# A change to a kernel

A Trainium2 kernel in raw Bass. Each change is traced through the code before it is run; then its result is given, and at the end why.

## The inputs

From the reference program:

~~~python
kernel_name = 'mk_seq_postln_d2_jaxref_r4_7f6b8a'
~~~

The reference program's inputs, by name, type and shape:

~~~text
L0_attn_x: float32 [2, 1024, 512]
L0_attn_wq: float32 [512, 512]
L0_attn_wk: float32 [512, 512]
L0_attn_wv: float32 [512, 512]
L0_attn_wo: float32 [512, 512]
L0_attn_lambda_q1: float32 [16]
L0_attn_lambda_k1: float32 [16]
L0_attn_lambda_q2: float32 [16]
L0_attn_lambda_k2: float32 [16]
L0_attn_subln_w: float32 [32]
L0_ffn_gate_w: int32 [2048, 512]
L0_ffn_gate_scale: float32 [2048]
L0_ffn_up_w: int32 [2048, 512]
L0_ffn_up_scale: float32 [2048]
L0_ffn_down_w: int32 [512, 2048]
L0_ffn_down_scale: float32 [512]
L1_attn_Wq: float32 [512, 512]
L1_attn_Wk: float32 [128, 512]
L1_attn_Wv: float32 [128, 512]
L1_attn_Wo: float32 [512, 512]
L1_attn_lambda_q1: float32 [16]
L1_attn_lambda_k1: float32 [16]
L1_attn_lambda_q2: float32 [16]
L1_attn_lambda_k2: float32 [16]
L1_attn_ln_w: float32 [32]
L1_ffn_weight: float32 [512, 512]
L1_ffn_scale_weight: float32 [512]
L1_ffn_bias: float32 [512]
~~~

## The kernel

This version passes the check below. Parts that the changes do not touch are left out, as marked.

~~~python
import math
from contextlib import ExitStack
import concourse.bass as bass
from concourse import mybir
F32 = mybir.dt.float32
BF16 = mybir.dt.bfloat16
I32 = mybir.dt.int32
F32R = mybir.dt.float32r
ALU = mybir.AluOpType
ACT = mybir.ActivationFunctionType
AX = mybir.AxisListType
ds = bass.ds
P = 128
B, T, D = 2, 1024, 512
TOK = B * T
KD = D // P
CH = 512
NCH = TOK // CH
NT = TOK // P
HD = 16
VD = 2 * HD
NH = D // VD
KV_HEADS = 4
PARTS = 2
# ... lines 25 to 28 left out
SROWS = len(Q_PART) * HD
FROWS = SROWS + 2
HALF = P // 2
STACK_LOADS = 2 * (len(Q_PART) + len(K_PART))
KT = T // P
QC = T // CH
QPC = CH // P
HEADS = B * NH
SBUF_ALIGN = 32
GT = 2
GROUPS = FT // GT
GROUP_BUFFERS = 2
H_SIZE = GROUP_BUFFERS * GT * CH
WRITTEN_OUT = 6
GW = KD * GT * P
EPS = 1e-5
LAMBDA_INIT = 0.8 - 0.6 * math.exp(-0.3 * 12)
# ... lines 46 to 56 stand in the diff
class Layer:
    def __init__(self, name, k_dims, v_dims, causal, pattern, first_pairs, copied_after):
        self.name, self.k_dims, self.v_dims, self.causal = name, k_dims, v_dims, causal
        self.k_heads = 2 if k_dims == D else 1
        self.q_tiles, self.k_tiles = D // P, k_dims // P
        self.units = NCH * (self.q_tiles + self.k_tiles)
        tiles = list(range(self.q_tiles + self.k_tiles))
        early = [0, self.q_tiles] + [m for m in tiles if m not in (0, self.q_tiles)]
        self.tile = [(c, m) for c in range(NCH) for m in (early if c else tiles)]
        self.steps = [(qc, kt, max(0, kt - QPC * qc) * P if causal else 0)
                      for qc in range(QC) for kt in range(QPC * (qc + 1) if causal else KT)]
        self.pairs = []
        for qt in range(KT):
            keys = (qt + 1) * P if causal else T
            for kc in range(-(-keys // CH)):
                self.pairs.append((qt, kc, min(CH, keys - kc * CH), causal and kc == qt // QPC))
        self.masking = [u for u, x in enumerate(self.pairs) if x[3]]
        self.qc_last = [max(s for s, x in enumerate(self.steps) if x[0] == qc) for qc in range(QC)]
        self.pattern, self.first_pairs, self.copied_after = pattern, first_pairs, copied_after
        self.items = self.projections() + self.heads()
        later = [x[1] for x in self.items[self.items.index(("shift", 0)):] if x[0] == "unit"]
        self.shift_store = later[1] if len(later) > 1 else None
        self.filled_at, self.bank_at = {}, {}
        bank = fills = 0
        for item in self.items:
            if item[0] == "pair":
                self.bank_at["maxima", *item[1:], 0], self.bank_at["maxima", *item[1:], 1] = bank, bank + 1
                fills += 1
                self.filled_at["maxima", *item[1:], 0] = self.filled_at["maxima", *item[1:], 1] = fills
                bank += 2
            elif item[0] in ("maxima", "shift", "turn"):
                fills += 1
                self.bank_at[item], self.filled_at[item] = bank, fills
                bank += 1
    def projections(self):
        MT = self.q_tiles + self.k_tiles
# ... lines 93 to 100 stand in the diff
            out.append(item)
            if shift_at == i:
                out.append(("shift", 0))
            while i >= start and at * (len(work) - start) < self.first_pairs * (i + 1 - start):
                out.append(("pair", *divmod(at, len(self.pairs))))
                at += 1
                if at == len(self.pairs):
                    shift_at = i + 1
        return out
    def heads(self):
        S, U = len(self.steps), len(self.pairs)
        done = {"score": [SUM_LAG] * 2, "maxima": [self.first_pairs] * 2, "sum": 0, "shift": 1}
        out, turns = [("score", *divmod(i, S), sub) for i in range(SUM_LAG) for sub in range(2)], []
        def take(name, size, sub):
            at = done[name][sub]
            done[name][sub] += 1
            if at < HEADS * size:
                out.append((name, *divmod(at, size), sub))
        for _ in range(HEADS):
            for what in self.pattern:
                if what in "SUV":
                    for _ in range(2 if what == "S" else 1):
                        take("score", S, 0 if done["score"][0] == done["score"][1] else 1)
                elif what in "PQR":
                    for sub in {"P": (0, 1), "Q": (0,), "R": (1,)}[what]:
                        take("maxima", U, sub)
                elif what == "X" and done["shift"] < HEADS:
                    out.append(("shift", done["shift"]))
                    done["shift"] += 1
                elif what == "T" and turns:
                    out.append(("turn", *turns.pop(0)))
                elif what == "W":
                    n, s = divmod(done["sum"], S)
                    out.append(("sum", n, s))
                    done["sum"] += 1
                    if s in self.qc_last:
                        turns.append((n, self.qc_last.index(s)))
        return out + [("turn", *t) for t in turns]
    def masked_before(self, n, u):
        at = self.masking.index(u)
        return (n, self.masking[at - 1]) if at else (n - 1, self.masking[-1])
    def v_column(self, n):
        tile = (n // NH) * KT
        col = (n % NH) * VD if self.v_dims == D else ((n % NH) // (NH // KV_HEADS)) * VD
# ... lines 145 to 154 stand in the diff
        self.offset = -(-nc.sbuf_base // SBUF_ALIGN) * SBUF_ALIGN
        self.whole = ctx.enter_context(nc.sbuf_tensor(name, [P, size], F32))
    def taken_by(self, user, shape, dtype, at=0):
        return self.nc.alloc_sbuf_tensor_at(f"{self.name}_{user}", shape, dtype, offset=self.offset + 4 * at)
class Split:
    def __init__(self, hi, lo):
        self.hi, self.lo = hi, lo
    def __getitem__(self, at):
        return Split(self.hi[at], self.lo[at])
def product(pe, out, terms, start=True, stop=True):
    passes = [x for lhs, rhs in terms for x in ((lhs.hi, rhs.hi), (lhs.hi, rhs.lo), (lhs.lo, rhs.hi))]
    for i, (lhs, rhs) in enumerate(passes):
        last = pe.matmul(out, lhs, rhs, start=start and i == 0, stop=stop and i == len(passes) - 1)
    return last
def wait_from_first(engine, semaphore, count):
    if not isinstance(count, int) or count > 0:
        engine.wait_ge(semaphore, count)
def attention_phase(nc, L, xT, q_parts_d, k_parts_d, v_sb, attn_area, w_first, neg_lambda, C, early_q, early_k, loads, w_d=None,
                    x_stage=None, xT_d=None):
    S, U, KH, MT = len(L.steps), len(L.pairs), L.k_heads, L.q_tiles + L.k_tiles
    PAIRS = HEADS // 2
    widths = [D, L.k_dims, L.v_dims]
    first_load = xT_d is not None
    attn = attn_area.whole
    with ExitStack() as ctx:
        sb = lambda n, s, d: ctx.enter_context(nc.sbuf_tensor(f"{L.name}_{n}", s, d))
        ps = lambda n, s, d: ctx.enter_context(nc.psum_tensor(f"{L.name}_{n}", s, d))
        sem = lambda n: ctx.enter_context(nc.semaphore(f"{L.name}_{n}"))
# ... lines 183 to 189 stand in the diff
        part = [[sb(f"part{r}{i}", [P, CH], F32R) for i in range(PARTS)] for r in range(PART_BUFFERS)]
# ... lines 191 to 198 stand in the diff
        shift = sb("shift", [P, 2 * KT], F32)
        shift_rows = [sb(f"shift_rows{i}", [2 * KT, P], F32R) for i in range(2)]
        if L.causal:
# ... lines 202 to 209 stand in the diff
            w_in, x_in = [None, sem("w_in1"), sem("w_in2")], [None] + [sem(f"x_in{c}") for c in range(1, NCH)]
            pool_hi, pool_lo = sem("pool_hi"), sem("pool_lo")
        split_hi, split_lo = sem("split_hi"), sem("split_lo")
        qk_done, v_done, v_kept = sem("qk_done"), sem("v_done"), sem("v_kept")
        part_hi, part_lo = sem("part_hi"), sem("part_lo")
        stored = [sem(f"stored{r}") for r in range(PART_BUFFERS)]
        q_in = [sem(f"q_in{i}") for i in range(PAIR_RING + 1)]
        shift_in = sem("shift_in")
        ready = sem("ready")
        scored, exped, masked, summed, out_copied = (sem("scored"), sem("exped"), sem("masked"), sem("summed"),
                                                     sem("out_copied"))
        filled, freed = sem("filled"), sem("freed")
        shift_made, shift_copied = sem("shift_made"), sem("shift_copied")
        out_recip, out_kept = sem("out_recip"), sem("out_kept")
        loaded = sem("loaded")
        block = ctx.enter_context(nc.Block())
        jobs = [(staged[0][:, i, :], w[0][:, i, :], None) for i in range(KD)]
        if first_load:
            jobs += [(x_stage[:, i, 0:CH], xT[:, i, 0:CH], None) for i in range(KD)]
# ... lines 229 to 231 left out
        def slot(p):
            return 1 + (p - 1) % PAIR_RING if p else 0
# ... lines 234 to 236 left out
        def diagonal(s):
            qc, kt, _ = L.steps[s]
            return L.causal and kt >= QPC * qc
        def selected(n, s):
            return n * sum(diagonal(i) for i in range(S)) + sum(diagonal(i) for i in range(s + 1))
        @block.sync
        def _(sp):
            def load(p):
                i = slot(p)
# ... lines 246 to 248 left out
                elif p > PAIR_RING:
                    sp.wait_ge(scored, (p - PAIR_RING + 1) * 4 * S)
                else:
                    wait_stored(QC * MT)
                    sp.wait_ge(v_done, NT // B * ((i - 1) // 2 + 1))
                for sub in range(2):
                    for at in range(len(Q_PART)):
                        rows = slice(HALF * sub + at * HD, HALF * sub + (at + 1) * HD)
                        kept = slice(Q_PART[at] * HD, (Q_PART[at] + 1) * HD)
                        first = 4 * p + sub
                        sp.dma_start(q[i][rows, :, :].bitcast(F32), q_parts_d[first:first + 3:2, kept, :].rearrange("s r t -> r s t")
# ... lines 260 to 262 left out
                        sp.dma_start(k[i][rows, :, :].bitcast(F32), k_parts_d[heads, kept, :].rearrange("s r t -> r s t")
                                     ).then_inc(q_in[i], 16)
                    if p <= PAIR_RING:
                        for h in range(KH):
                            sp.dma_start(k[i][HALF * sub + SROWS:HALF * sub + FROWS, h, :].bitcast(F32),
                                         ones_rows[:, :].bitcast(F32)).then_inc(q_in[i], 16)
            def shift_row(n):
                sp.wait_ge(shift_copied, 2 * (n + 1))
                for sub in range(2):
                    for i in range(2):
                        row = HALF * sub + SROWS + i
                        sp.dma_start(q[slot(n // 2)][row:row + 1, n % 2, :].bitcast(F32),
                                     shift_rows[i][sub * KT:(sub + 1) * KT, :].bitcast(F32)).then_inc(shift_in, 16)
            def load_w(i):
                sp.dma_start(staged[i], w_d[i].rearrange("(k p) n -> p k n", p=P)).then_inc(w_in[i], 16)
            def load_x(c):
                cols = slice(c * CH, (c + 1) * CH)
                sp.dma_start(x_stage[:, :, cols], xT_d.rearrange("(k p) n -> p k n", p=P)[:, :, cols]
                             ).then_inc(x_in[c], 16)
            def store(u):
                c, m = L.tile[u]
                dst, mm, dims = (q_parts_d, m, D) if m < L.q_tiles else (k_parts_d, m - L.q_tiles, L.k_dims)
                first = (c // QC) * (dims // HD) + mm * (P // HD)
                sp.wait_ge(part_lo, u + 1)
                for i in range(PARTS):
                    sp.dma_start(dst[first:first + P // HD, i * HD:(i + 1) * HD, (c % QC) * CH:(c % QC + 1) * CH],
                                 part[u % PART_BUFFERS][i][:, :].bitcast(F32)).then_inc(stored[u % PART_BUFFERS], 16)
            def wait_stored(units):
                for r in range(PART_BUFFERS):
                    sp.wait_ge(stored[r], 16 * PARTS * len(range(r, units, PART_BUFFERS)))
# ... lines 293 to 297 left out
            for what, *at in L.items:
                if what == "unit":
# ... lines 300 to 304 left out
                elif what == "values" and at[0] in (NT // B - 1, NT // B + QPC - 1):
                    load(1 + at[0] // (NT // B))
                elif what == "score":
# ... lines 308 to 310 left out
            wait_stored(L.units)
            load(3)
            load(4)
            for n in range(1, HEADS):
# ... lines 315 to 317 left out
            sp.wait_ge(shift_in, 64 * HEADS)
        @block.gpsimd
        def _(pool):
            pool.memset(ones_rows[:, :].bitcast(F32), 1.0).then_inc(ready, 1)
            if L.causal:
                pool.memset(mask[:, :], 0.0).then_inc(mask_made, 1)
                pool.wait_ge(mask_made, 1)
                pool.affine_select(out=mask[:, CH - P:CH], in_=mask[:, CH - P:CH], compare_op=ALU.is_ge, fill=MASKED,
                                   base=0, pattern=[[-1, P]], channel_multiplier=1).then_inc(mask_made, 1)
            if first_load:
                for c in range(1, NCH):
                    pool.wait_ge(x_in[c], 16)
                    for i in range(KD):
                        at = (slice(None), i, slice(c * CH, (c + 1) * CH))
                        pool.tensor_copy(xT.hi[at], x_stage[at]).then_inc(pool_hi, 1)
                        pool.wait_ge(pool_hi, (c - 1) * KD + i + 1)
                        pool.tensor_tensor(xT.lo[at], x_stage[at], xT.hi[at], ALU.subtract).then_inc(pool_lo, 1)
            for n in range(HEADS):
                for s in range(S):
# ... lines 337 to 343 stand in the diff
                    pool.wait_ge(summed, 2 * S)
                    for dst, src in loads:
                        pool.dma_start(dst, src).then_inc(loaded, 16)
            pool.wait_ge(loaded, 16 * len(loads))
        @block.tensor
        def _(pe):
            def take_bank(item):
                if L.bank_at[item] >= RING:
                    pe.wait_ge(freed, L.bank_at[item] - RING + 1)
            def pair(n, u, subs=(0, 1)):
                qt, kc, keys, _ = L.pairs[u]
                i = slot(n // 2)
                if u == 0:
                    pe.wait_ge(q_in[i], pair_loaded(n // 2))
                for sub in subs:
                    take_bank(("maxima", n, u, max(subs)))
                    rows = slice(HALF * sub, HALF * sub + SROWS)
                    filling = pe.matmul(p_ring[:, L.bank_at["maxima", n, u, sub] % RING, 0:keys],
                                        q[i][rows, n % 2, qt * P:(qt + 1) * P],
                                        k[i][rows, L.k_head(n), kc * CH:kc * CH + keys], start=True, stop=True)
                filling.then_inc(filled, 1)
            def turn_shift(n):
                pe.wait_ge(shift_made, n + 1)
                take_bank(("shift", n))
                pe.matmul(p_ring[0:2 * KT, L.bank_at["shift", n] % RING, 0:P], shift[:, :], C.ident[:, :], start=True,
# ... lines 369 to 383 stand in the diff
                step = n * S + s
                first, final = kt == 0, s == L.qc_last[qc]
                if step == 0:
                    pe.wait_ge(v_kept, NT)
                if first and n + qc:
                    pe.wait_ge(out_copied, QC * n + qc)
# ... lines 390 to 396 stand in the diff
                    for i, lhs in enumerate((v, ones[:, :])):
                        r0 = (2 * sub + i) * VD
                        summing = pe.matmul(p_out[r0:r0 + VD, off:CH], lhs, prob[step % PRING][:, sub, off:CH],
                                            start=first, stop=final)
                summing.then_inc(summed, 1)
            def turn(n, qc):
                pe.wait_ge(out_copied, QC * n + qc + 1)
# ... lines 404 to 417 stand in the diff
                    pe.wait_ge(split_lo, qk_jobs)
                if first_load and c and m == 0:
# ... lines 420 to 435 stand in the diff
                if what == "unit":
                    unit(*at)
                elif what == "values":
                    values(*at)
                elif what == "pair":
                    pair(*at)
                elif what == "maxima":
                    pair(*at[:2], at[2:])
                elif what == "score":
                    score(*at)
                elif what == "sum":
                    sum_up(*at)
                elif what == "turn":
                    turn(*at)
                else:
                    turn_shift(*at)
        @block.scalar
# ... lines 453 to 470 stand in the diff
                    act.wait_ge(came, 16)
                act.activation(to.hi, src, ACT.Copy).then_inc(split_hi, 1)
            for what, *at in L.items:
                if what == "unit":
                    u = at[0]
# ... lines 476 to 497 stand in the diff
                qt, kc, keys, masking = L.pairs[u]
                if u == 0 and n >= 2:
                    dve.wait_ge(shift_made, n - 1)
                for sub in subs:
                    dve.wait_ge(filled, L.filled_at["maxima", n, u, sub])
                    to = maxima[:, n % 2, sub * KT + qt, kc:kc + 1]
                    scores = p_ring[:, L.bank_at["maxima", n, u, sub] % RING, 0:keys]
                    if masking:
                        if (n, u, sub) == (0, L.masking[0], 0):
                            dve.wait_ge(mask_made, 2)
                        before = (n, u) > (0, L.masking[0]) and L.masked_before(n, u)
                        if before:
                            dve.wait_ge(freed, L.bank_at["maxima", before[0], before[1], sub] + 1)
                        dve.tensor_tensor_reduce(masked_scores[sub][:, 0:keys], scores, mask[:, CH - keys:CH], 1.0, MASKED,
# ... lines 512 to 514 left out
            def make_shift(n):
                dve.wait_ge(freed, max(L.bank_at["maxima", n, U - 1, sub] for sub in range(2)) + 1)
                if n:
                    dve.wait_ge(filled, L.filled_at["shift", n - 1])
                dve.tensor_reduce(shift[:, :], maxima[:, n % 2, :, :], AX.X, ALU.max, negate=True).then_inc(shift_made, 1)
            def copy_shift(n):
                turned = p_ring[0:2 * KT, L.bank_at["shift", n] % RING, 0:P]
                dve.wait_ge(filled, L.filled_at["shift", n])
# ... lines 523 to 530 left out
            def keep(n, qc):
                kept, bank = QC * n + qc, L.bank_at["turn", n, qc]
                dve.wait_ge(filled, L.filled_at["turn", n, qc])
                cols = p_ring[:, bank % RING, :].rearrange("p (b s w) -> p b s w", b=QPC, s=2)
                if kept:
                    dve.wait_ge(out_kept, kept)
                dve.reciprocal(recip[:, :, :, 0], cols[:, :, :, VD]).then_inc(out_recip, 1)
                dve.wait_ge(out_recip, kept + 1)
                dve.tensor_tensor(half[:, :, :, :], cols[:, :, :, 0:VD], recip[:, :, :, :].to_broadcast([P, QPC, 2, VD]),
                                  ALU.mult).then_inc(freed, 1)
                dve.wait_ge(freed, bank + 1)
                tiles = attn[:, :].rearrange("p (t c) -> p t c", c=D)
                tile = (n // NH) * KT + qc * QPC
                to = tiles[:, tile:tile + QPC, (n % NH) * VD:(n % NH + 1) * VD]
                dve.scalar_tensor_tensor(
                    out=to, in0=half[:, :, 1, :], scalar=neg_lambda, in1=half[:, :, 0, :],
                    op0=ALU.mult, op1=ALU.add).then_inc(out_kept, 1)
            dve.memset(ones[:, :], 1.0).then_inc(ready, 1)
            dve.memset(maxima[:, :, :, :], -3e38).then_inc(ready, 1)
            dve.wait_ge(ready, 3)
            for i, (src, to, _) in enumerate(jobs):
                dve.wait_ge(split_hi, i + 1)
                dve.tensor_tensor(to.lo, src, to.hi, ALU.subtract).then_inc(split_lo, 1)
            for what, *at in L.items:
# ... lines 555 to 561 stand in the diff
                    if at[1] == U - 1:
                        make_shift(at[0])
                elif what == "maxima":
                    reduce(*at[:2], at[2:])
                    if at[1] == U - 1 and L.bank_at[what, *at] > L.bank_at[what, *at[:2], 1 - at[2]]:
                        make_shift(at[0])
                elif what == "shift":
                    copy_shift(*at)
                elif what == "turn":
                    keep(*at)
def tile_pipeline(engine, *stages, written_out=WRITTEN_OUT):
    def step(i, par, live=lambda t: True):
        for lag, f in stages:
            if live(i - lag):
                f(i - lag, (par - lag) % 2)
    for i in range(written_out):
        step(i, i % 2, lambda t: t >= 0)
    if written_out < NT:
        with engine.Fori(0, (NT - written_out) // 2, 1) as j:
            for par in range(2):
                step(2 * j + (written_out + par), par)
    for i in range(NT, NT + max(lag for lag, _ in stages)):
        step(i, i % 2, lambda t: t < NT)
def mix_phase(nc, name, attn, wo_area, norm_w, x, xT, C, loads, convert=None):
    with ExitStack() as ctx:
        sb = lambda n, s, d: ctx.enter_context(nc.sbuf_tensor(f"{name}_{n}", s, d))
        ps = lambda n, s, d: ctx.enter_context(nc.psum_tensor(f"{name}_{n}", s, d))
        sem = lambda n: ctx.enter_context(nc.semaphore(f"{name}_{n}"))
        wo_stage = wo_area.whole[:, :].rearrange("p (k n) -> p k n", k=KD)
        wo = Split(sb("wo_hi", [P, KD, D], F32R), wo_area.taken_by(f"{name}_wo_lo", [P, KD, D], F32R))
        square = sb("square", [P, D], F32)
# ... lines 593 to 595 left out
        normed = [sb(f"normed{i}", [P, D], F32) for i in range(2)]
# ... lines 597 to 602 left out
        p_nT = ps("p_nT", [P, 2, KD, P], F32)
        p_o = ps("p_o", [P, 2, D], F32)
        p_yT = ps("p_yT", [P, 2, KD, P], F32)
# ... lines 606 to 613 left out
        block = ctx.enter_context(nc.Block())
# ... lines 615 to 623 left out
        def _(dve):
            def invert(t, par):
# ... lines 626 to 630 left out
                dve.tensor_tensor(normed[par][:, :].rearrange("p (h w) -> p h w", w=VD),
                                  attn[:, ds(t * D, D)].rearrange("p (h w) -> p h w", w=VD),
                                  inv_rms[:, :].unsqueeze(2).to_broadcast([P, NH, VD]), ALU.mult).then_inc(scaled, 1)
# ... lines 634 to 649 left out
            def mean_squares(t, par):
                dve.wait_ge(squared, t + 1)
                wait_from_first(dve, rooted, t)
                dve.tensor_reduce(mean_sq[:, :], square[:, :].rearrange("p (h w) -> p h w", w=VD), AX.X,
# ... lines 654 to 673 left out
        def _(act):
            def root(t, par):
                act.wait_ge(summed, t + 1)
                wait_from_first(act, inverted, t)
                act.activation(rms[:, :], mean_sq[:, :], ACT.Sqrt, bias=C.eps[:, 0:1], scale=1.0 / VD
                               ).then_inc(rooted, 1)
            def deviation(t, par):
                act.wait_ge(stat2, t + 1)
                wait_from_first(act, rstd_done, t)
                act.activation(std[:, :], mv[:, 1:2], ACT.Sqrt, bias=C.eps[:, 0:1]).then_inc(std_done, 1)
            def turned_value(t, par):
                act.wait_ge(turned, t + 1)
                wait_from_first(act, projected, t - 1)
                act.activation(normed_T[par].hi[:, :, :], p_nT[:, par, :, :], ACT.Copy).then_inc(turned_hi, 1)
            def squares(t, par):
                wait_from_first(act, summed, t)
                act.activation(square[:, :], attn[:, ds(t * D, D)], ACT.Square).then_inc(squared, 1)
# ... lines 691 to 694 left out
            def y_value(t, par):
                act.wait_ge(y_turned, t + 1)
                act.activation(xT.hi[:, :, ds(t * P, P)], p_yT[:, par, :, :], ACT.Copy).then_inc(y_hi, 1)
            for k in range(KD):
                act.wait_ge(wo_scaled, k + 1)
                act.activation(wo.hi[:, k, :], wo_stage[:, k, :], ACT.Copy).then_inc(wo_hi, 1)
# ... lines 701 to 703 left out
        def _(pe):
            def turn(t, par):
                pe.wait_ge(scaled, t + 1)
                wait_from_first(pe, turned_lo, t - 1)
                for i in range(KD):
                    last = pe.transpose(p_nT[:, par, i, :], normed[par][:, i * P:(i + 1) * P], C.ident[:, :])
                last.then_inc(turned, 1)
            def project(t, par):
                pe.wait_ge(turned_lo, t + 1)
                wait_from_first(pe, added, t - 1)
                product(pe, p_o[:, par, :], [(normed_T[par][:, i, :], wo[:, i, :]) for i in range(KD)]
                        ).then_inc(projected, 1)
            def turn_y(t, par):
                pe.wait_ge(y_done, t + 1)
                wait_from_first(pe, y_lo, t - 1)
                for i in range(KD):
                    last = pe.transpose(p_yT[:, par, i, :], x[:, t, i * P:(i + 1) * P], C.ident[:, :])
                last.then_inc(y_turned, 1)
            pe.wait_ge(wo_lo, KD)
            tile_pipeline(pe, (3, project), (5, turn_y), (1, turn), written_out=NT)
def convert_weights(pool, area, done=None):
    for i in range(3):
        piece = area.whole[:, i * GW:(i + 1) * GW]
        converted = pool.tensor_scalar(piece, piece.bitcast(I32), 1.0, -ZERO_POINT, ALU.mult, ALU.add)
        if done is not None:
            converted.then_inc(done, 1)
# ... lines 730 to 734 left out
def ffn_phase(nc, weights, areas, d_scale, room, scales, x, xT, C, loads):
    name = "ffn"
    with ExitStack() as ctx:
        sb = lambda n, s, d: ctx.enter_context(nc.sbuf_tensor(f"{name}_{n}", s, d))
        ps = lambda n, s, d: ctx.enter_context(nc.psum_tensor(f"{name}_{n}", s, d))
        sem = lambda n: ctx.enter_context(nc.semaphore(f"{name}_{n}"))
        w = [Split(sb(f"w{i}_hi", [P, 3 * GW], F32R), area.taken_by("lo", [P, 3 * GW], F32R))
             for i, area in enumerate(areas)]
        stage = [area.whole[:, :].bitcast(I32) for area in areas]
        real = [area.whole[:, :] for area in areas]
        cut = lambda i, part, **sizes: Split(*(a[:, part * GW:(part + 1) * GW].rearrange("p (k n) -> p k n", **sizes)
                                               for a in (w[i].hi, w[i].lo)))
        wg, wu, wd = ([cut(i, part, k=k) for i in range(2)] for part, k in ((0, KD), (1, KD), (2, GT)))
        h_shape = [P, GROUP_BUFFERS, GT, CH]
        h = Split(room.taken_by("h_hi", h_shape, F32R), room.taken_by("h_lo", h_shape, F32R, H_SIZE))
        h_full = [sb(f"h{i}", [P, CH], F32) for i in range(2)]
        silu = [sb(f"silu{i}", [P, CH], F32) for i in range(2)]
# ... lines 752 to 755 left out
        p_g = ps("p_g", [P, 2, CH], F32)
        p_u = ps("p_u", [P, 2, CH], F32)
        p_d = ps("p_d", [P, QPC, D], F32)
# ... lines 759 to 766 left out
        block = ctx.enter_context(nc.Block())
# ... lines 768 to 794 left out
        def _(pe):
            def gate_up(n, c, par):
                for i in range(GT):
                    m = n * GT + i
                    at = slice(c * CH, (c + 1) * CH)
                    wait_from_first(pe, silu_done, m - 1)
                    product(pe, p_g[:, i % 2, :], [(wg[par][:, k, i * P:(i + 1) * P], xT[:, k, at]) for k in range(KD)]
                            ).then_inc(g_done, 1)
                    wait_from_first(pe, h_done, m - 1)
                    product(pe, p_u[:, i % 2, :], [(wu[par][:, k, i * P:(i + 1) * P], xT[:, k, at]) for k in range(KD)]
                            ).then_inc(u_done, 1)
            def down(n, c, par, banks):
                pe.wait_ge(h_lo, GT * n + GT)
                for t in range(QPC):
                    wait_from_first(pe, added, n * QPC + t + 1 - banks)
                    product(pe, p_d[:, t % banks, :],
                            [(h[:, c % 2, i, t * P:(t + 1) * P], wd[par][:, i, :]) for i in range(GT)]
                            ).then_inc(d_done, 1)
            def turn(c):
                for t in range(QPC):
# ... lines 815 to 817 left out
                    for i in range(KD):
                        last = pe.transpose(p_yT[:, t % 2, i, :], x[:, u, i * P:(i + 1) * P], C.ident[:, :])
                    last.then_inc(y_turned, 1)
            def group(g, par):
                pe.wait_ge(w_lo, 3 * g + 3)
                for c in range(NCH):
# ... lines 824 to 828 left out
                    if isinstance(g, int) and g and c >= 2:
                        turn(c - 2)
            over_groups(pe, group)
            down(GROUPS * NCH - 1, NCH - 1, 1, 2)
            turn(NCH - 2)
            turn(NCH - 1)
        @block.scalar
        def _(act):
            def gate_up(g, c, par):
                n = g * NCH + c
                for i in range(GT):
# ... lines 840 to 848 left out
                    act.activation(h.hi[:, c % 2, i, :], h_full[i % 2][:, :], ACT.Copy).then_inc(h_hi, 1)
            def prepare(g, par, i):
# ... lines 851 to 855 left out
                act.activation(w[par].hi[:, piece], real[par][:, piece], ACT.Copy).then_inc(w_hi, 1)
            def deviation(c):
                act.wait_ge(stat2, (c + 1) * QPC)
                wait_from_first(act, rstd_done, c)
                act.activation(std[:, :], mv[:, :, 1], ACT.Sqrt, bias=C.eps[:, 0:1]).then_inc(std_done, 1)
# ... lines 861 to 865 left out
            def y_value(c):
                for t in range(QPC):
                    u = c * QPC + t
                    act.wait_ge(y_turned, u + 1)
                    act.activation(xT.hi[:, :, u * P:(u + 1) * P], p_yT[:, t % 2, :, :], ACT.Copy).then_inc(y_hi, 1)
# ... lines 871 to 889 left out
        def _(dve):
# ... lines 891 to 935 left out
            def prepare(g, par, i):
# ... lines 937 to 940 left out
                if i == 2:
                    wait_from_first(dve, w_real, 3 * g)
                    for k in range(GT):
                        cols = slice(2 * GW + k * D, 2 * GW + (k + 1) * D)
# ... lines 945 to 968 left out
def linear_phase(nc, w_area, scale, bias, x, xT, out_d, C):
    name = "lin"
    BANKS = 4
    with ExitStack() as ctx:
        sb = lambda n, s, d: ctx.enter_context(nc.sbuf_tensor(f"{name}_{n}", s, d))
        ps = lambda n, s, d: ctx.enter_context(nc.psum_tensor(f"{name}_{n}", s, d))
        sem = lambda n: ctx.enter_context(nc.semaphore(f"{name}_{n}"))
        w_stage = w_area.whole[:, :].rearrange("p (k n) -> p k n", k=KD)
        w = Split(sb("w_hi", [P, KD, D], F32R), w_area.taken_by("lin_w_lo", [P, KD, D], F32R))
# ... lines 978 to 981 left out
        p_o = ps("p_o", [P, 2, D], F32)
# ... lines 983 to 987 left out
        block = ctx.enter_context(nc.Block())
        tile = lambda t: x[:, ds(t, 1), :].squeeze(1)
        @block.sync
        def _(sp):
            for t in range(NT):
                sp.wait_ge(y_done, t + 1)
                sp.dma_start(out_d[t * P:(t + 1) * P, :], x[:, t, :]).then_inc(stored, 16)
            sp.wait_ge(stored, 16 * NT)
        @block.gpsimd
        def _(pool):
            with pool.Fori(0, NT, 1) as t:
                pool.tensor_tensor(tile(t), tile(t), bias, ALU.add).then_inc(biased, 1)
        @block.tensor
        def _(pe):
            def project(t, par):
                wait_from_first(pe, added, t - 1)
                product(pe, p_o[:, par, :], [(xT[:, i, t * P:(t + 1) * P], w[:, i, :]) for i in range(KD)]
                        ).then_inc(o_done, 1)
            pe.wait_ge(w_lo, KD)
            tile_pipeline(pe, (0, project), written_out=NT)
        @block.scalar
        def _(act):
            def deviation(t, par):
                act.wait_ge(stat2, t + 1)
                wait_from_first(act, rstd_done, t)
                act.activation(std[:, :], mv[:, 1:2], ACT.Sqrt, bias=C.eps[:, 0:1]).then_inc(std_done, 1)
# ... lines 1014 to 1017 left out
            for k in range(KD):
                act.wait_ge(w_scaled, k + 1)
                act.activation(w.hi[:, k, :], w_stage[:, k, :], ACT.Copy).then_inc(w_hi, 1)
# ... lines 1021 to 1049 left out
def setup_phase(nc, C, lambdas, neg_lambda, norm_ws, norm_w, loads):
    with ExitStack() as ctx:
        sb = lambda n, s, d: ctx.enter_context(nc.sbuf_tensor(f"set_{n}", s, d))
        sem = lambda n: ctx.enter_context(nc.semaphore(f"set_{n}"))
# ... lines 1054 to 1059 left out
        block = ctx.enter_context(nc.Block())
        @block.sync
        def _(sp):
            for dst, src in loads:
                sp.dma_start(dst, src).then_inc(rest_in, 16)
            for l in range(2):
# ... lines 1066 to 1069 left out
                for i in range(P // VD):
                    sp.dma_start(norm_w[i * VD:(i + 1) * VD, l:l + 1], norm_ws[l].unsqueeze(1)).then_inc(rest_in, 16)
            sp.wait_ge(rest_in, 16 * (len(loads) + 2 * (P // VD)))
        @block.gpsimd
        def _(pool):
            pool.memset(C.ident[:, :], 0.0).then_inc(blank, 1)
            pool.memset(C.eps[:, :], EPS).then_inc(blank, 1)
            pool.wait_ge(blank, 2)
            pool.affine_select(out=C.ident[:, :], in_=C.ident[:, :], compare_op=ALU.not_equal, fill=1.0, base=0,
# ... lines 1079 to 1090 left out
        def _(act):
            act.wait_ge(products, 2)
            act.activation(lam[:, :, :], dots[:, :, :], ACT.Exp).then_inc(exps, 1)
def program(nc, A, out):
    dram = lambda n, s, d: nc.dram_tensor(n, s, d, kind="Internal").ap()
    q_parts = [dram(f"q_parts{l}", (B * D // HD, PARTS * HD, T), F32) for l in range(2)]
    k_parts = [dram(f"k_parts{l}", (B * L.k_dims // HD, PARTS * HD, T), F32) for l, L in enumerate((L0, L1))]
    x0 = A["L0_attn_x"].rearrange("b t d -> (b t) d")
    out = out.rearrange("b t d -> (b t) d")
    with ExitStack() as ctx:
        sb = lambda n, s, d: ctx.enter_context(nc.sbuf_tensor(n, s, d))
        C = Constants()
        C.ident = sb("ident", [P, P], F32)
        C.eps = sb("eps", [P, 1], F32)
# ... lines 1105 to 1107 left out
        x_area = Area(ctx, nc, "x", NT * D)
        x = x_area.whole
        x_tiles = x[:, :].rearrange("p (t c) -> p t c", c=D)
        xT_rooms = [Area(ctx, nc, f"xT{i}", KD * TOK) for i in range(2)]
        xT = Split(*(room.taken_by("all", [P, KD, TOK], F32R) for room in xT_rooms))
        attn_area = Area(ctx, nc, "attn", NT * D)
        attn = attn_area.whole
        wo_area = Area(ctx, nc, "wo", KD * D)
# ... lines 1116 to 1119 left out
        setup_phase(
            nc, C, [[A[f"L{l}_attn_lambda_{x}"] for x in ("q1", "k1", "q2", "k2")] for l in range(2)], neg_lambda,
            [A["L0_attn_subln_w"], A["L1_attn_ln_w"]], norm_w,
            [(attn[:, 0:KD * D].rearrange("p (k n) -> p k n", k=KD), by_k(qkv0_w[0])),
             (x_stage[:, :, 0:CH], by_k(A["x_T"])[:, :, 0:CH]),
             (scales[:, 0, :], A["L0_ffn_gate_scale_T"]), (scales[:, 1, :], A["L0_ffn_up_scale_T"])])
        with ExitStack() as layer:
            v_sb = layer.enter_context(nc.sbuf_tensor("v_all0", [P, NT * L0.v_dims], F32))
            attention_phase(nc, L0, xT, q_parts[0], k_parts[0], v_sb, attn_area, 0, neg_lambda[0][:, 0:1], C,
                            x_area.taken_by("early_q", [P, 2, TOK], F32R)[:, :, 0:T],
                            x_area.taken_by("early_k", [P, 2, TOK], F32R, 2 * TOK)[:, :, 0:T],
                            [(x_tiles, x0.rearrange("(t p) d -> p t d", p=P)), (wo_stage, by_k(A["L0_attn_wo_T"]))],
                            qkv0_w, x_stage, A["x_T"])
        with ExitStack() as layer:
            ffn_areas = [Area(layer, nc, f"ffn_w{i}", 3 * GW) for i in range(2)]
            d_scale = layer.enter_context(nc.sbuf_tensor("d_scale", [P, D], F32))
            w_gud = [by_k(A[f"L0_ffn_{w}_w_T"]) for w in ("gate", "up", "down")]
            loads = [(d_scale[:, :], A["L0_ffn_down_scale"].partition_broadcast(P))]
            mix_phase(nc, "mix0", attn, wo_area, norm_w[:, 0:1], x_tiles, xT, C,
                      loads + ffn_group_loads(ffn_areas[0].whole[:, :].bitcast(I32), w_gud, 0), ffn_areas[0])
            qkv1_loads, w_at = [], 2 * H_SIZE
            for w in ("Wq", "Wk", "Wv"):
                src = by_k(A[f"L1_attn_{w}_T"])
                width = KD * src.shape[2]
                qkv1_loads.append((attn[:, w_at:w_at + width].rearrange("p (k n) -> p k n", k=KD), src))
                w_at += width
            ffn_phase(nc, w_gud, ffn_areas, d_scale, attn_area, scales, x_tiles, xT, C, qkv1_loads)
        with ExitStack() as layer:
            v_sb = layer.enter_context(nc.sbuf_tensor("v_all1", [P, NT * L1.v_dims], F32))
# ... lines 1149 to 1151 left out
            attention_phase(nc, L1, xT, q_parts[1], k_parts[1], v_sb, attn_area, 2 * H_SIZE, neg_lambda[1][:, 0:1], C,
                            early_q[:, :, :], early_k[:, :, :], [(wo_stage, by_k(A["L1_attn_Wo_T"]))])
            early.close()
            lin_area = Area(layer, nc, "lin_w", KD * D)
            lin_rows = layer.enter_context(nc.sbuf_tensor("lin_rows", [P, 2, D], F32))
            mix_phase(nc, "mix1", attn, wo_area, norm_w[:, 1:2], x_tiles, xT, C,
# ... lines 1158 to 1160 left out
            linear_phase(nc, lin_area, lin_rows[:, 0, :], lin_rows[:, 1, :], x_tiles, xT, out, C)
# ... lines 1162 to 1167 left out
def kernel(**inputs):
# ... lines 1169 to 1181 left out
    out = nc.dram_tensor("out", (B, T, D), F32, kind="ExternalOutput").ap()
# ... lines 1183 to 1185 left out
~~~

## The check

Each version is built for the chip and then run in the instruction-level simulator with its race detector on. The run must end, and the outputs must be finite and agree with the reference within bounds. A version can fail by a data race, a semaphore race, a deadlock, NaN or inf, wrong values, a read of memory that it has not written, or a refusal by the build. The simulator fills memory that was never written with NaN and refuses most reads of bytes that still belong to an earlier tile.

## Change 1, to the kernel above

~~~diff
--- before.py
+++ after.py
@@ -46,11 +46,11 @@
 MASKED = -1e30
 ZERO_POINT = 128.0
 PRING = 4
-RING = 4
-SCORE_BANKS = 3
-WORK_BANKS = 4
+RING = 3
 PAIR_RING = 4
 SUM_LAG = 2
+QK_BANKS = 3
+V_BANKS = 2
 PART_BUFFERS = 3
 EARLY_UNITS = 4
 LOAD_SLOTS = 6
@@ -93,8 +93,6 @@
         work = []
         for c in range(NCH):
             work += [("unit", c * MT + m) for m in range(MT)] + [("values", c * QPC + t) for t in range(QPC)]
-        self.work_at = {x: i % WORK_BANKS for i, x in enumerate(work)}
-        self.work_ahead = {x: work[i - WORK_BANKS] if i >= WORK_BANKS else None for i, x in enumerate(work)}
         out, at, shift_at = [], 0, None
         start = MT + QPC + EARLY_UNITS - 1 + LOAD_SLOTS
         for i, item in enumerate(work):
@@ -145,10 +143,10 @@
         return tile, col
     def k_head(self, n):
         return n % 2 if self.k_heads == 2 else 0
-L0 = Layer("l0", D, D, False, "SQRWTURSQRWWVUQVQRWWQRQUVURWQRVUQVWURQVURWXVURQWWQVQRSWUVURQRWVUQVPWWUVQRURWWTV",
-           24, (5, 3))
-L1 = Layer("l1", D // 4, D // 4, True, "QQRSWRSQRUVQWRSUQRWWTSQVWXTRSUPWWRPSQVWWRQUVPSQURWWWV",
-           20, (5, 3))
+L0 = Layer("l0", D, D, False, "VVPWVRQVURWWUQURQVWTSSPWURUQWVRQSRWUQRUWUQVURQWXTWWRVVPUWVVRQWRQUURWWRQVQWVUQ",
+           24, (3, 1))
+L1 = Layer("l1", D // 4, D // 4, True, "UUVURWRQVVRWQSQQWWRVQSVQWXWRQRWRVUVQRVWQRUUUVRWQVRUUQUTTWWWQR",
+           20, (2, 2))
 class Area:
     def __init__(self, ctx, nc, name, size):
         self.nc, self.name = nc, name
@@ -183,7 +181,7 @@
         w_at = [KD * sum(widths[:i]) for i in range(3)]
         staged = [attn_area.whole[:, w_first + at:w_first + at + KD * x].rearrange("p (k n) -> p k n", k=KD)
                   for at, x in zip(w_at, widths)]
-        w_area = Area(ctx, nc, f"{L.name}_w_hi", max(KD * sum(widths), PRING * 2 * CH + CH + 2 * QPC * VD))
+        w_area = Area(ctx, nc, f"{L.name}_w_hi", max(KD * sum(widths), PRING * 2 * CH + 2 * CH + 2 * QPC * VD))
         w = [Split(w_area.taken_by(f"w{n}", [P, KD, x], F32R, at),
                    attn_area.taken_by(f"{L.name}_w{n}_lo", [P, KD, x], F32R, w_first + at))
              for n, at, x in zip("qkv", w_at, widths)]
@@ -191,8 +189,8 @@
         q = [early_q] + [xT.hi[:, 2 * (i % 2):2 * (i % 2) + 2, (i // 2) * T:(i // 2 + 1) * T] for i in range(PAIR_RING)]
         k = [early_k] + [xT.lo[:, 2 * (i % 2):2 * (i % 2) + KH, (i // 2) * T:(i // 2 + 1) * T] for i in range(PAIR_RING)]
         prob = [w_area.taken_by(f"prob{i}", [P, 2, CH], F32, i * 2 * CH) for i in range(PRING)]
-        sums = w_area.taken_by("sums", [P, CH], F32, PRING * 2 * CH)
-        half = w_area.taken_by("half", [P, QPC, 2, VD], F32, PRING * 2 * CH + CH)
+        sums = w_area.taken_by("sums", [P, 2, CH], F32, PRING * 2 * CH)
+        half = w_area.taken_by("half", [P, QPC, 2, VD], F32, PRING * 2 * CH + 2 * CH)
         ones_rows = attn_area.taken_by(f"{L.name}_ones_rows", [2, T], F32R, NT * D - T)
         ones = sb("ones", [P, VD], F32)
         maxima = sb("maxima", [P, 2, 2 * KT, 2], F32)
@@ -202,8 +200,10 @@
             masked_scores = [sb(f"masked_scores{i}", [P, CH], BF16) for i in range(2)]
             mask, mask_made = sb("mask", [P, CH], F32), sem("mask_made")
         recip = sb("recip", [P, QPC, 2, 1], F32)
-        p_work = ps("p_work", [P, WORK_BANKS, CH], F32)
-        p_score, p_out = p_work[:, 0:SCORE_BANKS, :], p_work[:, SCORE_BANKS, :]
+        p_work = ps("p_work", [P, QK_BANKS + V_BANKS, CH], F32)
+        p_qk, p_v = p_work[:, 0:QK_BANKS, :], p_work[:, QK_BANKS:QK_BANKS + V_BANKS, :]
+        p_score = p_work[:, 0:4, :].rearrange("p (i s) c -> p i s c", s=2)
+        p_out = p_work[:, 4, :]
         p_ring = ps("p_ring", [P, RING, CH], F32)
         w_in = x_in = 3 * [None]
         if first_load:
@@ -337,7 +337,7 @@
                     if diagonal(s):
                         off = L.steps[s][2]
                         part = prob[(n * S + s) % PRING][:, :, off:off + P]
-                        pool.wait_ge(exped, 2 * (n * S + s + 1))
+                        pool.wait_ge(exped, n * S + s + 1)
                         pool.affine_select(out=part, in_=part, compare_op=ALU.is_ge, fill=0.0, base=0,
                                            pattern=[[0, 2], [1, P]], channel_multiplier=-1).then_inc(masked, 1)
                 if n == 1:
@@ -369,15 +369,17 @@
                           stop=True).then_inc(filled, 1)
             def score(n, s, sub):
                 qc, kt, off = L.steps[s]
-                i, at = slot(n // 2), 2 * (n * S + s) + sub
-                if at < SCORE_BANKS:
-                    pe.wait_ge(v_kept, NT - WORK_BANKS + 1 + at)
-                else:
-                    pe.wait_ge(exped, at - SCORE_BANKS + 1)
+                i, step = slot(n // 2), n * S + s
+                if step == 0:
+                    pe.wait_ge(part_lo, L.units)
+                elif step == 1:
+                    pe.wait_ge(v_kept, NT - 1)
                 if s == 0 and sub == 0:
                     pe.wait_ge(shift_in, 64 * (n + 1))
+                if step >= 2:
+                    pe.wait_ge(exped, step - 1)
                 rows = slice(HALF * sub, HALF * sub + FROWS)
-                pe.matmul(p_score[:, at % SCORE_BANKS, off:CH], k[i][rows, L.k_head(n), kt * P:(kt + 1) * P],
+                pe.matmul(p_score[:, step % 2, sub, off:CH], k[i][rows, L.k_head(n), kt * P:(kt + 1) * P],
                           q[i][rows, n % 2, qc * CH + off:(qc + 1) * CH], start=True, stop=True).then_inc(scored, 1)
             def sum_up(n, s):
                 qc, kt, off = L.steps[s]
@@ -390,7 +392,7 @@
                 if diagonal(s):
                     pe.wait_ge(masked, selected(n, s))
                 else:
-                    pe.wait_ge(exped, 2 * (step + 1))
+                    pe.wait_ge(exped, step + 1)
                 tile, col = L.v_column(n)
                 v = v_sb[:, (tile + kt) * L.v_dims + col:(tile + kt) * L.v_dims + col + VD]
                 for sub in range(2):
@@ -404,14 +406,8 @@
                 take_bank(("turn", n, qc))
                 for i in range(QPC):
                     turning = pe.transpose(p_ring[:, L.bank_at["turn", n, qc] % RING, i * P:(i + 1) * P],
-                                           sums[:, i * P:(i + 1) * P], C.ident[:, :])
+                                           sums[:, qc, i * P:(i + 1) * P], C.ident[:, :])
                 turning.then_inc(filled, 1)
-            def wait_work_bank(*item):
-                ahead = L.work_ahead[item]
-                if ahead and ahead[0] == "unit":
-                    pe.wait_ge(part_lo, ahead[1] + 1)
-                elif ahead:
-                    pe.wait_ge(v_kept, ahead[1] + 1)
             def unit(u):
                 c, m = L.tile[u]
                 if u == 0:
@@ -420,16 +416,18 @@
                     pe.wait_ge(pool_lo, KD * c)
                 if u == L.q_tiles:
                     pe.wait_ge(split_lo, qk_jobs + KD)
-                wait_work_bank("unit", u)
+                if u >= QK_BANKS:
+                    pe.wait_ge(part_lo, u + 1 - QK_BANKS)
                 lhs, mm = (w[0], m) if m < L.q_tiles else (w[1], m - L.q_tiles)
-                product(pe, p_work[:, L.work_at["unit", u], :],
+                product(pe, p_qk[:, u % QK_BANKS, :],
                         [(lhs[:, i, mm * P:(mm + 1) * P], xT[:, i, c * CH:(c + 1) * CH]) for i in range(KD)]
                         ).then_inc(qk_done, 1)
             def values(t):
                 if t == 0:
                     pe.wait_ge(split_lo, qk_jobs + 2 * KD)
-                wait_work_bank("values", t)
-                product(pe, p_work[:, L.work_at["values", t], 0:L.v_dims],
+                if t >= V_BANKS:
+                    pe.wait_ge(v_kept, t + 1 - V_BANKS)
+                product(pe, p_v[:, t % V_BANKS, 0:L.v_dims],
                         [(xT[:, i, t * P:(t + 1) * P], w[2][:, i, :]) for i in range(KD)]).then_inc(v_done, 1)
             pe.wait_ge(ready, 3)
             for what, *at in L.items:
@@ -453,18 +451,16 @@
         def _(act):
             def copy_out(n, qc):
                 act.wait_ge(summed, n * S + L.qc_last[qc] + 1)
-                if n + qc:
-                    before = ("turn", n, qc - 1) if qc else ("turn", n - 1, QC - 1)
-                    act.wait_ge(filled, L.filled_at[before])
-                act.activation(sums[:, :], p_out[:, :], ACT.Copy).then_inc(out_copied, 1)
-            def exp(n, s, sub):
+                if n:
+                    act.wait_ge(filled, L.filled_at["turn", n - 1, qc])
+                act.activation(sums[:, qc, :], p_out[:, :], ACT.Copy).then_inc(out_copied, 1)
+            def exp(n, s):
                 qc, kt, off = L.steps[s]
                 step = n * S + s
-                at = 2 * step + sub
-                act.wait_ge(scored, at + 1)
+                act.wait_ge(scored, 2 * (step + 1))
                 if step >= PRING:
                     act.wait_ge(summed, step - PRING + 1)
-                act.activation(prob[step % PRING][:, sub, off:CH], p_score[:, at % SCORE_BANKS, off:CH], ACT.Exp,
+                act.activation(prob[step % PRING][:, :, off:CH], p_score[:, step % 2, :, off:CH], ACT.Exp,
                                scale=HD ** -0.5).then_inc(exped, 1)
             for i, (src, to, came) in enumerate(jobs):
                 if came:
@@ -476,22 +472,21 @@
                     act.wait_ge(qk_done, u + 1)
                     if u >= PART_BUFFERS:
                         act.wait_ge(stored[u % PART_BUFFERS], 16 * PARTS * (u // PART_BUFFERS))
-                    act.activation(part[u % PART_BUFFERS][0][:, :], p_work[:, L.work_at["unit", u], :], ACT.Copy
+                    act.activation(part[u % PART_BUFFERS][0][:, :], p_qk[:, u % QK_BANKS, :], ACT.Copy
                                    ).then_inc(part_hi, 1)
                 elif what == "values":
                     t = at[0]
                     act.wait_ge(v_done, t + 1)
-                    act.activation(v_sb[:, t * L.v_dims:(t + 1) * L.v_dims], p_work[:, L.work_at["values", t], 0:L.v_dims], ACT.Copy
+                    act.activation(v_sb[:, t * L.v_dims:(t + 1) * L.v_dims], p_v[:, t % V_BANKS, 0:L.v_dims], ACT.Copy
                                    ).then_inc(v_kept, 1)
             copies = {}
             for n in range(HEADS):
                 for qc, s in enumerate(L.qc_last):
-                    at = 2 * (n * S + s) + 1 + L.copied_after[qc]
-                    copies.setdefault(min(at, 2 * HEADS * S - 1), []).append((n, qc))
-            for at in range(2 * HEADS * S):
-                exp(*divmod(at // 2, S), at % 2)
-                for done in copies.get(at, []):
-                    copy_out(*done)
+                    copies.setdefault(min(n * S + s + L.copied_after[qc], HEADS * S - 1), []).append((n, qc))
+            for step in range(HEADS * S):
+                exp(*divmod(step, S))
+                for at in copies.get(step, []):
+                    copy_out(*at)
         @block.vector
         def _(dve):
             def reduce(n, u, subs=(0, 1)):
@@ -555,7 +550,7 @@
                 if what == "unit":
                     u = at[0]
                     dve.wait_ge(part_hi, u + 1)
-                    dve.tensor_tensor(part[u % PART_BUFFERS][1][:, :], p_work[:, L.work_at["unit", u], :],
+                    dve.tensor_tensor(part[u % PART_BUFFERS][1][:, :], p_qk[:, u % QK_BANKS, :],
                                       part[u % PART_BUFFERS][0][:, :], ALU.subtract).then_inc(part_lo, 1)
                 elif what == "pair":
                     reduce(*at)
~~~

### Trace

1. The diff, in order.
 - Constants: `RING` 4→3, `QK_BANKS` 3, `V_BANKS` 2.
 - `work_at`/`work_ahead` are removed.
 - New patterns and `copied_after`: L0 `(3, 1)`, L1 `(2, 2)`. L1's `first_pairs` stays 20.
 - `w_area` gets a larger minimum, `sums` becomes `[P, 2, CH]`, and `half` moves by CH.
 - PSUM: `p_work` has 5 banks, split into `p_qk`, `p_v`, `p_score` and `p_out`.
 - Pool's `exped` wait is halved.
 - `score`, `sum_up`, `turn`, `unit` and `values` get new waits and banks.
 - ACT: `copy_out`, `exp` and the copy schedule change.
 - DVE: the unit residual reads `p_qk`.

2. PSUM space. `p_work` is 5 banks of 512 fp32 and `p_ring` is 3, which makes 8. The Trainium skill's PSUM page gives 8 banks of 2 KiB per partition, so this fits exactly. Each matmul output stays in one bank: `p_score[:, step % 2, sub, off:CH]` is bank 2*(step%2)+sub.

3. Do the first scores land on live projection banks? `p_qk` is banks 0-2, `p_v` 3-4, scores 0-3, and `p_out` bank 4.
 - Step 0 writes banks 0 and 1 after `pe.wait_ge(part_lo, L.units)`. DVE's residual is the last reader of every unit bank, and it waits on `part_hi`, so ACT's read is done as well.
 - Step 1 writes banks 2 and 3. Bank 3 held values t=14 (14%2=0), and `v_kept` ≥ 15 covers t=0..14. Values 15 sits in bank 4, which step 1 does not touch.
 - Sum step 0 writes bank 4 after `v_kept` ≥ NT.
 Every handover has its wait.

4. Steady projection banks. Unit u waits `part_lo` ≥ u-2, so unit u-3 is drained before its bank returns. For u=3 that is `part_lo` ≥ 1. Values t waits `v_kept` ≥ t-1, so t-2 is drained. ACT and DVE walk `L.items` in PE's order, so neither wait points forward.

5. Score reuse. Step 2 reuses banks 0 and 1 and waits `exped` ≥ 1, which is exp(0). Step 13 waits `exped` ≥ 12, which is exp(11). `exp` waits `scored` ≥ 2(step+1), which covers both subs, since scores alternate sub 0 and 1. It reads two adjacent banks in one ACT instruction; the partition comes from dim 0 and the later dims are element steps, which is legal. `prob[step % 4]` is rewritten after `summed` ≥ step-3, so sum step-4 is done.

6. Consumers of `exped`. `exped` now rises once per step. Pool waits n*S+s+1 and `sum_up` waits step+1, or `masked` on diagonals. `affine_select` works on SBUF only. No wait on the doubled count is left in the printed lines.

7. `sums` by qc. `copy_out(n, qc)` writes half qc and for n>0 waits until turn(n-1, qc) has filled. For n=0 each half is fresh. Turn reads `sums[:, qc]` after `out_copied` ≥ QC*n+qc+1. `p_out` is restarted only after `out_copied` ≥ QC*n+qc. No reader is left uncovered.

8. Overlays. 4*1024+1024+256 = 5376 floats. L0's weights need 6144, so its area does not grow. L1's area was max(3072, 4864) and becomes 5376, growth of 2 KiB. `half` starts at 5120, past `sums` at 4096..5119. Exp, `sums` and `half` overwrite dead weights: `scored` comes from scores issued after all projections, and the skill's TensorE page says MATMULs complete in program order.

9. `RING`=3. A pair on banks b, b+1 waits `freed` ≥ (b+1)-3+1 = b-1, so b-2 is free, which is the slot of b+1; b-3 is free too. DVE frees in item order. `filled` rises once after both matmuls, and both needed banks are already obtainable, so three banks do not lock.

10. Can L1's order deadlock? S=12, `qc_last` is 3 and 11. Scores start at 4 subs.
 - Tally at the sums: 8 at sum 0, 10 at sum 1, 12 at sums 2-3, 16 at sums 4-6, 20 at sum 7, 24 at sum 8, 28 at sums 9-11. That is 24 per head.
 - Sum 4 needs copy(0,0), which follows exp(5), hence 12 scores; 16 are issued.
 - Sum 12 needs exp(13), hence 28 scores; 32 are issued.
 - Upper side: score step k needs k-5 sums. Sub 27 (k=13) needs 8 and has 9.
 - Copy (0,1) after exp(13) needs 12 sums before score step 16, sub 32, which comes after sum 12.
 - `X` comes after four R and more Q, so maxima reach 20+4=24=2U and `shift_made` is reachable.

11. L0: S=16, `qc_last` is 7 and 15, copies after exp(10) and exp(16).
 - Sum 8 needs 22 scores; about 27 are issued.
 - Just before it, step 13 needs exp(11), hence 8 sums, and exactly sums 0-7 are issued. This is the tightest point, and it holds.
 - Sum 16 needs exp(16), 34 scores. The first four pattern letters of head 1 bring the count past 36.
 - `copy_out(n, 1)` needs turn(n-1, 1), popped at the first `T` of head n, before those scores. `copy_out(n, 0)` needs turn(n-1, 0), popped in the head before.
 - At `X`, maxima are at 24+10, at least 32.

12. Would L0's lead drift between heads? The Q and R tallies are 13 each with 3 P, giving 16, and W is 16. The score letters must give 32 subs. A hand tally lands at 32 or 33. A surplus of one per head would move the step-13 point forward and lock within a few heads, because `take` only drops work past the last head. The printed letters are too close to call by hand here, so this remains the main residual risk.

13. DVE's `make_shift(n)` waits for shift n-1 to fill. Shift 0 is in the projections, and shift(n-1) is emitted in head n-2, before the eighth maxima of head n-1. This closes.

14. Weighing. Banks, counters and overlays are consistent. The riskiest new access is the step-1 score into bank 3, closed by `pe.wait_ge(v_kept, NT - 1)`. The only live doubt is the L0 pattern's balance, which would show as a deadlock. The forecast is a pass.

Verdict before the run: it passes the check (chance of passing: 72 in 100).

### Result

The version passed the check. It also gave the right result on a Trainium2 chip.

## Why change 1 passed

A near version deadlocked:

~~~text
DeadlockException: Deadlock detected!
simulate(): machine quiescent with 10 timeline(s) still parked — deadlock:
  Core 0: ACT waits for PE, PE waits for ACT.
  The program has branches, so an instruction said to be still to come may never run.
  Core 0: ACT is stuck at I-24496 (Activation, kernel.py:457): l1_filled (Sem211) is 57 and must be >= 71. PE I-19044 (Matmult, kernel.py:368) would add 1, but comes 6 instructions after I-19037, where PE is stuck; 786 more instructions would add to it.
[cut]
~~~

From that version to this one:

~~~diff
--- before.py
+++ after.py
@@ -182,5 +182,5 @@
         staged = [attn_area.whole[:, w_first + at:w_first + at + KD * x].rearrange("p (k n) -> p k n", k=KD)
                   for at, x in zip(w_at, widths)]
-        w_area = Area(ctx, nc, f"{L.name}_w_hi", max(KD * sum(widths), PRING * 2 * CH + CH + 2 * QPC * VD))
+        w_area = Area(ctx, nc, f"{L.name}_w_hi", max(KD * sum(widths), PRING * 2 * CH + 2 * CH + 2 * QPC * VD))
         w = [Split(w_area.taken_by(f"w{n}", [P, KD, x], F32R, at),
                    attn_area.taken_by(f"{L.name}_w{n}_lo", [P, KD, x], F32R, w_first + at))
@@ -190,6 +190,6 @@
         k = [early_k] + [xT.lo[:, 2 * (i % 2):2 * (i % 2) + KH, (i // 2) * T:(i // 2 + 1) * T] for i in range(PAIR_RING)]
         prob = [w_area.taken_by(f"prob{i}", [P, 2, CH], F32, i * 2 * CH) for i in range(PRING)]
-        sums = w_area.taken_by("sums", [P, CH], F32, PRING * 2 * CH)
-        half = w_area.taken_by("half", [P, QPC, 2, VD], F32, PRING * 2 * CH + CH)
+        sums = w_area.taken_by("sums", [P, 2, CH], F32, PRING * 2 * CH)
+        half = w_area.taken_by("half", [P, QPC, 2, VD], F32, PRING * 2 * CH + 2 * CH)
         ones_rows = attn_area.taken_by(f"{L.name}_ones_rows", [2, T], F32R, NT * D - T)
         ones = sb("ones", [P, VD], F32)
@@ -407,5 +407,5 @@
                 for i in range(QPC):
                     turning = pe.transpose(p_ring[:, L.bank_at["turn", n, qc] % RING, i * P:(i + 1) * P],
-                                           sums[:, i * P:(i + 1) * P], C.ident[:, :])
+                                           sums[:, qc, i * P:(i + 1) * P], C.ident[:, :])
                 turning.then_inc(filled, 1)
             def unit(u):
@@ -452,8 +452,7 @@
             def copy_out(n, qc):
                 act.wait_ge(summed, n * S + L.qc_last[qc] + 1)
-                if n + qc:
-                    before = ("turn", n, qc - 1) if qc else ("turn", n - 1, QC - 1)
-                    act.wait_ge(filled, L.filled_at[before])
-                act.activation(sums[:, :], p_out[:, :], ACT.Copy).then_inc(out_copied, 1)
+                if n:
+                    act.wait_ge(filled, L.filled_at["turn", n - 1, qc])
+                act.activation(sums[:, qc, :], p_out[:, :], ACT.Copy).then_inc(out_copied, 1)
             def exp(n, s):
                 qc, kt, off = L.steps[s]
~~~

The fragile place is layer L1, whose pattern puts both turns late, at `TT`, after nine `W`. In head 1 those letters issue turn (0,1) and then turn (1,0). Sum (1,4) opens the second `qc` and must wait for `out_copied` ≥ 3, which is `copy_out(1, 0)`.

Near version: one `sums` buffer made `copy_out(1, 0)` wait for turn (0,1), which PE issues only after sum (1,8). PE stops at sum (1,4) and ACT at the copy, so each waits for the other.

The message fits by count. Fills are 20 pairs plus shift 0, then 24 maxima, a shift and one turn in head 0: 47. Ten maxima before the fifth `W` of head 1 give 57. At `TT`, 22 maxima and the shift give 70, so turn (0,1) is 71. The Matmult named six instructions ahead is likely the shift at `X`, the next fill.

This version: `act.wait_ge(filled, L.filled_at["turn", n - 1, qc])` asks for turn (0,0), fill 45, already made in head 0. Separate halves `sums[:, qc, :]` make the weaker wait sufficient, since turn (0,1) still reads the other half. The deciding rule comes from the code: in-order PE items, and a wait that must not point past them.

The trace in hindsight. The forecast was right. Step 7 found the per-`qc` halves and their waits, but no step placed L1's turns against sum (1,4), the near version's fault; step 11 placed turns for L0 only.

Step 11: "about 27 are issued" is 26; "exactly sums 0-7 are issued" is false, since step 13 begins at sub 26, after the eleventh `W`, with 11 sums issued. Nor is it "the tightest point": step 12 begins at sub 24, needs 7 sums and has 8.

Step 12: "lands at 32 or 33" is exactly 32: 13 `V`, 13 `U`, 3 `S` counted twice. Its drift doubt was countable, and the result settles it.

Step 13: "before the eighth maxima of head n-1" is false: that shift follows all maxima of head n-1. It still precedes the last maxima of head n, so the wait closes.

To carry over. When a static item order or the buffer behind a copy changes, find for each copy's wait the item that satisfies it, and check in every layer's pattern that PE issues it before the first item that needs that copy.
